# A change to a kernel

A Trainium2 kernel in Tile. Each change is traced through the code before it is run; then its result is given, and at the end why.

## The inputs

From the reference program:

~~~python
kernel_name = 'mk_decoder_preln_d1_seqx_r4_23ee3c'
~~~

The reference program's inputs, by name, type and shape:

~~~text
x: float32 [4, 512, 512]
ctx_512: float32 [4, 512, 128]
L0_attn_weight_qkv: float32 [3072, 512]
L0_attn_weight_proj: float32 [512, 2048]
L0_ffn_gate_w: float32 [8, 512]
L0_ffn_w1: float32 [8, 352, 512]
L0_ffn_w2: float32 [8, 352, 512]
L0_ffn_w3: float32 [8, 512, 352]
L0_ffn_sw1: float32 [704, 512]
L0_ffn_sw2: float32 [704, 512]
L0_ffn_sw3: float32 [512, 704]
~~~

## The kernel

This version passes the check below. Parts that the changes do not touch are left out, as marked.

~~~python
from contextlib import ExitStack
import concourse.bass as bass
import concourse.tile as tile
from concourse import mybir
from concourse.masks import make_causal_mask, make_identity
from concourse._compat import with_exitstack
F32 = mybir.dt.float32
BF16 = mybir.dt.bfloat16
AF = mybir.ActivationFunctionType
ALU = mybir.AluOpType
AX = mybir.AxisListType
PSUM = bass.MemoryType.PSUM
P = 128
B, S, HID = 4, 512, 512
NT = S // P
NC = HID // P
NKV, QPG, D = 4, 4, 128
XKV, XG, XD = 8, 4, 16
E, I = 8, 352
IS = 2 * I
# ... lines 21 to 26 stand in the diff
MASK = -3.0e38
@with_exitstack
def decoder_kernel(
    ctx: ExitStack,
# ... lines 31 to 43 left out
):
    nc = tc.nc
    const = ctx.enter_context(tc.tile_pool(name="const", bufs=1))
    xpool = ctx.enter_context(tc.tile_pool(name="xpool", bufs=1))
    small = ctx.enter_context(tc.tile_pool(name="small", bufs=4))
    ident = const.tile([P, P], F32, tag="ident", name="ident")
# ... lines 50 to 55 left out
    nc.gpsimd.affine_select(
# ... lines 57 to 59 left out
        fill=0.0,
        base=0,
        pattern=[[1, P]],
# ... lines 63 to 65 left out
    nc.gpsimd.iota(
        column,
        pattern=[[1, P]],
# ... lines 69 to 72 left out
    back = const.tile([P, TT], F32, tag="back", name="back")
    nc.gpsimd.iota(
        back,
        pattern=[[1, TT]],
        base=-TT,
# ... lines 78 to 80 left out
    rownum = const.tile([P, 1], F32, tag="rownum", name="rownum")
    nc.gpsimd.iota(
        rownum,
        pattern=[[0, 1]],
        base=0,
# ... lines 86 to 103 stand in the diff
    )
    mhalf = const.tile([P, NT], F32, tag="mhalf", name="mhalf")
    nc.gpsimd.memset(mhalf, -0.5)
    before = const.tile([P, E, E], F32, tag="before", name="before")
    nc.gpsimd.memset(before, 1.0)
    nc.gpsimd.affine_select(
        out=before,
        in_=before,
        compare_op=ALU.is_gt,
        fill=0.0,
        base=0,
        pattern=[[1, E], [-1, E]],
        channel_multiplier=0,
    )
    pinned_mm, pinned = True, False
# ... lines 119 to 131 left out
    xb = [xpool.tile([P, NT, HID], F32, tag=f"x{b}", name=f"x{b}") for b in range(B)]
    def norm_parts(b, dst, vector, gpsimd, engine):
        mv = small.tile([P, NT, 2], F32, tag="mv", name=f"mv{b}")
        def moments(s):
            st = small.tile([P, 6], F32, tag="st", name=f"st{b}_{s}")
            vector.bn_stats(st, xb[b][:, s, :])
            vector.bn_aggr(mv[:, s, :], st)
        rstd = small.tile([P, NT], F32, tag="rstd", name=f"rstd{b}")
# ... lines 140 to 158 stand in the diff
    late_pj = ctx.enter_context(ExitStack())
    pj = late_pj.enter_context(tc.tile_pool(name="proj", bufs=1, side="right"))
    late_wp = ctx.enter_context(ExitStack())
    wp = late_wp.enter_context(tc.tile_pool(name="wattn", bufs=1))
# ... lines 163 to 169 left out
    def five(tag, name, parts=(1,) * 5):
        t = wp.tile([P, 5 * S], F32, tag=tag, name=name)
        ends = [S * sum(parts[:k]) for k in range(len(parts) + 1)]
# ... lines 173 to 191 left out
    def prepare(n):
        b, kv = divmod(n, XKV)
        q, k = heads(cqTs[n % NB]), heads(ckTs[n % NB])
        r = (kv % 2) * 64
        if n >= NB:
            sync.dma_start(q[:, XD, :], rows0)
        for h in range(XG):
            sync.dma_start(
                q[h, 0:XD, :], cxnT[r + h * XD : r + (h + 1) * XD, kv // 2, :]
            )
            sync.dma_start(k[h, 0:XD, :], ctxT[kv * XD : (kv + 1) * XD, :])
    with ExitStack() as ph:
        p2 = ph.enter_context(tc.tile_pool(name="a2", bufs=2))
        ps = ph.enter_context(tc.tile_pool(name="aps", bufs=2, space=PSUM))
# ... lines 206 to 210 left out
        for g in range(NKV):
# ... lines 212 to 216 left out
            wqk.append(t)
            if g == 0:
                for c in range(NC):
                    nc.sync.dma_start(wv[:, c], wqkv_v[:, c, :, (QPG + 1) * D :])
            t = pj.tile([P, QPG, HID], F32, tag=f"wpr{g}", name=f"wpr{g}")
            nc.sync.dma_start(
                t,
                wprojT[g * QPG * D : (g + 1) * QPG * D].rearrange(
                    "(h p) d -> p h d", p=P
                ),
            )
            wpr.append(t)
            if g + 1 < B:
# ... lines 230 to 243 stand in the diff
            xns[0], parts = [], []
            def moments(s):
                st = small.tile([P, 6], F32, tag="st", name=f"fst{s}")
                mv = small.tile([P, 2], F32, tag="fmv", name=f"fmv{s}")
                rstd = small.tile([P, 1], F32, tag="frstd", name=f"frstd{s}")
                vector.bn_stats(st, xb[0][:, s, :])
                vector.bn_aggr(mv, st)
                vector.tensor_scalar(rstd, mv[:, 1:2], EPS, None, ALU.add)
                nc.gpsimd.tensor_tensor(rstd, rstd, mhalf[:, 0:1], ALU.pow)
# ... lines 253 to 259 stand in the diff
                xns[0].append(xn)
            moments(0)
            for s in range(1, NT):
                moments(s)
                apply(s - 1)
            apply(NT - 1)
# ... lines 266 to 272 stand in the diff
        def product(name, operands, done):
            held = []
            def job(k, lhsT, rhs):
                if k == 0:
                    held.append(ps.tile([P, S], F32, tag="mm", name=name))
                tensor.matmul(
                    held[0], lhsT=lhsT, rhs=rhs, start=k == 0, stop=k == len(operands) - 1
                )
                if k == len(operands) - 1:
                    done(held[0])
            return [
                lambda k=k, o=o: job(k, *(o() if callable(o) else o))
# ... lines 285 to 296 stand in the diff
                        (
                            xnTs[b][:, c, s * P : (s + 1) * P],
                            wv[:, c].rearrange("p g d -> p (g d)"),
                        )
                        for c in range(NC)
                    ],
# ... lines 303 to 308 stand in the diff
                    kT = p2.tile([P, S], F32, tag="kT", name=f"kT{b}_{g}")
                    nc.scalar.copy(kT, t)
                    kTs[b, g] = kT
                else:
                    qT = p2.tile([P, S], F32, tag="qT", name=f"qT{b}_{g}_{h}", bufs=3)
                    nc.scalar.mul(qT, t, QSCALE)
                    qTs[b, g, h] = qT
            return product(
                f"pq{b}_{g}_{h}",
                [(wqk[g][:, c, h * D : (h + 1) * D], xnTs[b][:, c, :]) for c in range(NC)],
                done,
            )
        def output(b, g):
            jobs = []
            for s in range(NT if b < B - 1 else 1):
                xs = xb[b][:, s, :]
                jobs += product(
                    f"pj{b}_{g}_{s}",
                    [
                        (outs[b, g][h][:, s * P : (s + 1) * P], wpr[g][:, h, :])
                        for h in range(QPG)
                    ],
                    lambda t, xs=xs: nc.vector.tensor_tensor(xs, t, xs, ALU.add),
                )
            return jobs
# ... lines 334 to 340 stand in the diff
                n = (i + 1) * P
                sc = ps.tile([P, S], F32, tag="sc", name=f"sc{b}_{g}_{h}_{i}")
                tensor.matmul(
                    sc[:, :n], lhsT=qT[:, i * P : n], rhs=kT[:, :n], start=True, stop=True
                )
                nc.vector.tensor_tensor(
                    sc[:, i * P : n], sc[:, i * P : n], maskf, ALU.add
                )
                nc.vector.tensor_reduce(
# ... lines 350 to 356 stand in the diff
                    accum_out=sm[:, i : i + 1],
                )
# ... lines 359 to 398 stand in the diff
        for s, count in enumerate((20, 8, 9, 4)):
            keep_busy(count)
            turn(0, s)
# ... lines 402 to 410 stand in the diff
                turn_tokens(s, xns[B][s], t)
        def claim_queries():
            nonlocal cqTs
# ... lines 414 to 418 left out
        def claim_values():
            nonlocal rows0, rows1
            *some, t = five("wqk2", "cv", (2, 2, 1))
            vpad.extend(v.rearrange("p (s k d) -> p s k d", s=NT, k=XKV) for v in some)
# ... lines 423 to 438 left out
        early = {
# ... lines 440 to 447 left out
            (3, 1): [lambda: clear_values(0), ones],
            (3, 2): [lambda: clear_values(1)],
            (3, 3): [lambda: pad_values(0)],
# ... lines 451 to 526 stand in the diff
    gate = fpool.tile([P, NC, E], F32, tag="gate", name="gate")
    HALF = P // 2
    late_sh = ctx.enter_context(ExitStack())
    def open_shared():
        nonlocal sh, sw12, swl, sw3, hT
        sh = late_sh.enter_context(tc.tile_pool(name="shared", bufs=1, side="right"))
        sw12 = sh.tile([P, NC, 2, IS - HALF], F32, tag="sw12", name="sw12")
        swl = sh.tile([P, NC, 2, HALF], F32, tag="swl", name="swl")
        sw3 = sh.tile([P, NI, HID], F32, tag="sw3", name="sw3")
        hT = [sh.tile([P, S], F32, tag=f"hT{j}", name=f"shT{j}") for j in range(NI)]
        w12 = [w.rearrange("(c p) i -> p c i", p=P) for w in (sw1T, sw2T)]
        moves = []
        for j in range(NI - 1):
            cols = slice(j * P, (j + 1) * P)
# ... lines 541 to 548 left out
    def group(jobs, bank, name, operands, done):
        held = []
        for k, (lhsT, rhs) in enumerate(operands):
            def job(k=k, lhsT=lhsT, rhs=rhs):
                if k == 0:
                    held.append(bank(name))
                tensor.matmul(
                    held[0], lhsT=lhsT, rhs=rhs, start=k == 0, stop=k == len(operands) - 1
                )
                if k == len(operands) - 1:
                    done(held[0])
# ... lines 560 to 567 left out
    def shared_jobs(b, bank):
        jobs = []
        fn = fnTs[b]
        for j in range(NI - 1):
            sl = []
            def gate_(t, j=j, sl=sl):
                sl.append(sh.tile([P, S], F32, tag="sl", name=f"sl{b}_{j}", bufs=2))
# ... lines 575 to 589 left out
        def both(t):
            sl = sh.tile([P, S], F32, tag="sl", name=f"sl{b}_l", bufs=2)
# ... lines 592 to 617 left out
        return jobs
    with ExitStack() as ph:
        p1 = ph.enter_context(tc.tile_pool(name="c1", bufs=1))
        p2 = ph.enter_context(tc.tile_pool(name="c2", bufs=2))
        ps = ph.enter_context(tc.tile_pool(name="cps", bufs=1, space=PSUM))
        NU = B * XKV
        xn, *more = five("wqk3", "cxn", (4, 1))
        xn = xn.rearrange("p (s d) -> p s d", s=NT)
        for b in range(2, B):
            more.append(p1.tile([P, S], F32, tag=f"ctx{b}", name=f"ctx{b}"))
        for b in range(1, B):
            load_context(b, more[b - 1])
        sync.dma_start(gate, gateT.rearrange("(c p) e -> p c e", p=P))
        def single(name):
# ... lines 632 to 637 stand in the diff
                lambda s=s: turn_tokens(s, xn[:, s, :], single(f"tx{b}_{s}"))
                for s in range(NT)
            ]
        nmxs = {}
        def row_maxima(n, step, mm, tag="s1"):
            q, k = cqTs[n % NB], ckTs[n % NB]
            s, gp = divmod(step, 2)
            if step == 0:
                nmxs[n] = p2.tile([P, NT, XG], F32, tag="nmx", name=f"cnmx{n}")
            scs = [
                ps.tile([P, S], F32, tag=tag, name=f"s1_{n}_{step}_{i}", bufs=3)
# ... lines 649 to 680 left out
        def weights(n, step, mm, tag="s2"):
            q, k = cqTs[n % NB], ckTs[n % NB]
            t, gp = step // 2, 1 - step % 2
            scs = [
                ps.tile([P, S], F32, tag=tag, name=f"s2_{n}_{step}_{i}", bufs=3)
# ... lines 686 to 716 left out
        def take(n, po):
# ... lines 718 to 720 left out
        def add_heads(n, oT):
            b, kv = divmod(n, XKV)
            t = single(f"to{n}")
            for s in range(NT):
                tensor.transpose(quarter(t, s), oT[:, s * P : (s + 1) * P], ident)
            t = t.rearrange("p (s g d) -> p s g d", s=NT, d=32)
            rs = p2.tile([P, NT, XG], F32, tag="rs", name=f"crs{n}")
            vector.reciprocal(rs, t[:, :, :, XD])
            o = p2.tile([P, NT, XG, XD], F32, tag="o", name=f"co{n}")
            vector.tensor_tensor(
                o,
                t[:, :, :, 0:XD],
                rs.unsqueeze(3).to_broadcast([P, NT, XG, XD]),
                ALU.mult,
            )
            xs = xb[b][:, :, kv * 64 : (kv + 1) * 64]
            gpsimd.tensor_tensor(xs, xs, o.rearrange("p s g d -> p s (g d)"), ALU.add)
        def route(b):
# ... lines 739 to 744 stand in the diff
                t = single(f"tf{b}_{s}")
                for c in range(NC):
                    tensor.transpose(quarter(t, c), xn[:, s, c * P : (c + 1) * P], ident)
                scalar.copy(
                    fnTs[b][:, :, s * P : (s + 1) * P],
                    t.rearrange("p (c d) -> p c d", c=NC),
                )
                if s == NT - 1:
                    sync.dma_start(
                        normed[b * S : (b + 1) * S].rearrange("(s p) d -> p s d", p=P), xn
                    )
            return parts, [lambda s=s: tokens(s) for s in range(NT)]
        def logits(b, bank, then):
            held = []
            def part(s):
                if s == 0:
                    t = bank(f"lg{b}")[:, 0 : NT * E]
                    held.append(t.rearrange("p (s e) -> p s e", e=E))
                for c in range(NC):
                    tensor.matmul(
                        held[0][:, s, :],
                        lhsT=fnTs[b][:, c, s * P : (s + 1) * P],
                        rhs=gate[:, c, :],
                        start=c == 0,
                        stop=c == NC - 1,
                    )
                if s == NT - 1:
                    then(held[0])
            return [lambda s=s: part(s) for s in range(NT)]
# ... lines 774 to 782 stand in the diff
            def exp():
                vector.tensor_reduce(mx, lg, AX.X, ALU.max)
                vector.tensor_tensor(
                    pb, lg, mx.unsqueeze(2).to_broadcast([P, NT, E]), ALU.subtract
                )
                scalar.activation(pb, pb, AF.Exp)
            def divide():
                vector.tensor_reduce(mx, pb, AX.X, ALU.add)
                vector.reciprocal(mx, mx)
                vector.tensor_tensor(
                    pb, pb, mx.unsqueeze(2).to_broadcast([P, NT, E]), ALU.mult
                )
                vector.tensor_copy(probs[:, these, :], pb)
# ... lines 796 to 798 left out
            def count():
# ... lines 800 to 809 left out
        def bank(name):
            tag = "fill" if busy else spare[0]
            spare.append(spare.pop(0))
            return ps.tile([P, S], F32, tag=tag, name=name, bufs=3 if tag == "s2" else 1)
        jobs, fill, po, last, oT = [], [], None, None, None
# ... lines 815 to 832 left out
        moments, turn = [], []
        pinned = True
# ... lines 835 to 839 left out
        for i in range(0, LAG, 2):
            n, step = divmod(i, 8)
            mm = []
# ... lines 843 to 850 left out
        for i in range(LAG, NU * 8):
            n, step = divmod(i, 8)
# ... lines 853 to 884 left out
                nextpo = ps.tile([P, S], F32, tag="po", name=f"cpo{m}")
# ... lines 886 to 909 left out
        for i in range(NU * 8 - LAG, NU * 8, 2):
            m, mstep = divmod(i, 8)
            mm = []
# ... lines 913 to 920 left out
            if mstep == 0:
                po = ps.tile([P, S], F32, tag="po", name=f"cpo{m}")
            last = (m, po, ws[1] + ws[0], mstep // 2)
# ... lines 924 to 933 left out
        parts, tokens = route(B - 1)
# ... lines 935 to 939 left out
        parts = logits(B - 1, single, lambda lg: chosen.extend(choose(B - 1, lg)))
# ... lines 941 to 949 left out
        pinned = pinned_mm = False
    late_wp.close()
    wall = ctx.enter_context(tc.tile_pool(name="wall", bufs=1))
    w1all = wall.tile([P, E, NC, I], F32, tag="w1all", name="w1all")
    w2all = wall.tile([P, E, NC, I], F32, tag="w2all", name="w2all")
    slots, gains = [], []
    with ExitStack() as ph:
        ps = ph.enter_context(tc.tile_pool(name="dps", bufs=1, space=PSUM))
        pd = ph.enter_context(ExitStack())
        p2 = pd.enter_context(tc.tile_pool(name="d2", bufs=1))
# ... lines 960 to 963 left out
        for d in range(1, TT):
            nc.tensor.matmul(
                pos[:, d:, :],
                lhsT=ones16,
                rhs=sel[:, : TT - d, :],
                start=False,
                stop=d == TT - 1,
            )
        tot = ps.tile([P, E], F32, tag="tot", name="tot")
        for d in range(TT):
            nc.tensor.matmul(
                tot, lhsT=ones16, rhs=sel[:, d, :], start=d == 0, stop=d == TT - 1
# ... lines 976 to 982 stand in the diff
        ahead = p2.tile([P, E, E], F32, tag="ahead", name="ahead")
        nc.vector.tensor_tensor(
            ahead, before, ntile.unsqueeze(1).to_broadcast([P, E, E]), ALU.mult
        )
        first = p2.tile([P, E], F32, tag="first", name="first")
        nc.vector.tensor_reduce(first, ahead, AX.X, ALU.add)
        end = p2.tile([P, E], F32, tag="end", name="end")
# ... lines 990 to 999 stand in the diff
        slot = p2.tile([P, TT, E], F32, tag="slot", name="slot")
        nc.vector.tensor_tensor(
            slot, pos, first.unsqueeze(1).to_broadcast([P, TT, E]), ALU.add
        )
        for k in range(2):
            mine = p2.tile([P, TT, E], F32, tag="mine", name=f"mine{k}")
            nc.vector.scalar_tensor_tensor(
                mine, ranks, float(k), slot, ALU.is_equal, ALU.mult
            )
            at = p2.tile([P, TT], F32, tag="at", name=f"at{k}")
            nc.vector.tensor_reduce(at, mine, AX.X, ALU.add)
            t = fpool.tile([P, TT], I32, tag=f"slots{k}", name=f"slots{k}")
            nc.vector.tensor_copy(t, at)
# ... lines 1013 to 1016 left out
            t = fpool.tile([P, TT], F32, tag=f"gains{k}", name=f"gains{k}")
            nc.vector.tensor_reduce(t, mine, AX.X, ALU.add)
            gains.append(t)
        TT2 = 2 * TT
        both = p2.tile([P, TT2], I32, tag="both", name="both")
        for k in range(2):
            nc.vector.tensor_copy(both[:, k * TT : (k + 1) * TT], slots[k])
        parts = []
        for op, value in ((ALU.bitwise_and, P - 1), (ALU.arith_shift_right, 7)):
            i = p2.tile([P, TT2], I32, tag=f"i{value}", name=f"i{value}")
            nc.vector.tensor_scalar(i, both, value, None, op)
            f = p2.tile([P, TT2], F32, tag=f"f{value}", name=f"f{value}")
            nc.vector.tensor_copy(f, i)
# ... lines 1030 to 1036 stand in the diff
            in_tile = p2.tile([P, TT, NTILE], BF16, tag="in_tile", name=f"in_tile{k}")
# ... lines 1038 to 1044 stand in the diff
            nc.vector.tensor_tensor(
                at_place,
                column.unsqueeze(1).to_broadcast([P, TT, P]),
                place[:, half].unsqueeze(2).to_broadcast([P, TT, P]),
                ALU.is_equal,
            )
            nc.vector.tensor_scalar(nums[:, :, 0], in_tile, rownum, None, ALU.mult)
            nc.vector.tensor_tensor(
                nums[:, :, 1],
                in_tile,
                back.unsqueeze(2).to_broadcast([P, TT, NTILE]),
                ALU.mult,
# ... lines 1057 to 1093 left out
        def gather_rows(t):
            xg = rx.tile([P, HID], F32, tag="xg", name=f"xg{t}", bufs=4)
            nc.gpsimd.indirect_dma_start(
                out=xg,
                out_offset=None,
                in_=normed,
                in_offset=bass.IndirectOffsetOnAxis(ap=picked[:, t : t + 1], axis=0),
            )
            xgs[t] = xg
        def turn_rows(t, ps, bufs=2):
            xT = rx.tile([P, NC, P], F32, tag="xT", name=f"xT{t}")
            bank = ps.tile([P, NC, P], F32, tag="t", name=f"xt{t}", bufs=bufs)
            for c in range(NC):
                tensor.transpose(bank[:, c, :], xgs[t][:, c * P : (c + 1) * P], ident)
            nc.scalar.copy(xT, bank)
            xTs[t] = xT
        jobs = shared_jobs(
            B - 1, lambda name: ps.tile([P, S], F32, tag="fill", name=name, bufs=4)
        )
        for job in jobs[:-12]:
# ... lines 1114 to 1119 left out
        for job in jobs[-12:]:
            job()
    late_sh.close()
    rows = out.rearrange("b s d -> (b s) d")
    with ExitStack() as ph:
        wl = ph.enter_context(tc.tile_pool(name="wall3", bufs=1, side="right"))
        p2 = ph.enter_context(tc.tile_pool(name="r2", bufs=2))
        ps = ph.enter_context(tc.tile_pool(name="rps", bufs=2, space=PSUM))
# ... lines 1128 to 1133 left out
        def owner_of(t):
            loads, (e,) = nc.values_load_multi_w_load_instructions(
                owner[0:1, t : t + 1],
                engines=[mybir.EngineType.PE],
                min_val=0,
                max_val=E - 1,
                skip_runtime_bounds_check_because="a count of at most E - 1 by its minimum",
                bass_reorder=False,
            )
            for i in loads:
                tc.keep_in_program_order(i)
            return e
        def project(t, e, w, tag):
            h = ps.tile([P, I], F32, tag=tag, name=f"{tag}_{t}")
            for c in range(NC):
                tensor.matmul(
                    h,
                    lhsT=xTs[t][:, c, :],
                    rhs=w[:, e, c, :],
                    start=c == 0,
                    stop=c == NC - 1,
                )
            return h
        def turn_hidden(t, hm):
            ht = ps.tile([P, len(IC), P], F32, tag="ht", name=f"ht{t}", bufs=1)
            for ic, (i0, m) in enumerate(IC):
                tensor.transpose(ht[:m, ic, :], hm[:, i0 : i0 + m], ident)
            hT = p2.tile([P, len(IC), P], F32, tag="hT", name=f"hT{t}")
            nc.vector.tensor_copy(hT[:, 0:2, :], ht[:, 0:2, :])
            nc.vector.tensor_copy(hT[: I - 256, 2, :], ht[: I - 256, 2, :])
            return hT
        def leave(t, e, hT):
            y = ps.tile([P, HID], F32, tag="y", name=f"y{t}", bufs=1)
            for ic, (_, m) in enumerate(IC):
                tensor.matmul(
                    y,
                    lhsT=hT[:m, ic, :],
                    rhs=w3all[:m, e, ic, :],
                    start=ic == 0,
                    stop=ic == len(IC) - 1,
                )
            yo = p2.tile([P, HID], F32, tag="yo", name=f"yo{t}")
            nc.scalar.activation(yo, y, AF.Copy, scale=gain[:, t : t + 1])
            nc.gpsimd.indirect_dma_start(
                out=rows,
                out_offset=bass.IndirectOffsetOnAxis(ap=picked[:, t : t + 1], axis=0),
                in_=yo,
                in_offset=None,
                bounds_check=B * S - 1,
                oob_is_err=False,
                compute_op=ALU.add,
            )
# ... lines 1186 to 1193 stand in the diff
            sl = p2.tile([P, I], F32, tag="sl", name=f"sl{t}")
            nc.scalar.activation(sl, h1, AF.Silu)
# ... lines 1196 to 1202 stand in the diff
            nc.vector.tensor_tensor(hm, h2, sl, ALU.mult)
            late.append((t, e, hm))
            turned += [(u, o, turn_hidden(u, hm)) for u, o, hm in now[1:]]
            for some in turned:
                leave(*some)
# ... lines 1208 to 1213 stand in the diff
    L0_attn_weight_qkv,
    L0_attn_weight_proj,
    L0_ffn_gate_w,
    L0_ffn_w1,
# ... lines 1218 to 1222 left out
):
# ... lines 1224 to 1241 left out
    for name, a in laid.items():
        a = np.ascontiguousarray(a)
        arrays[f"in_{name}"] = a
        args.append(
            nc.dram_tensor(
# ... lines 1247 to 1249 left out
    args.append(nc.dram_tensor("out_0", (B, S, HID), F32, kind="ExternalOutput").ap())
# ... lines 1251 to 1254 left out
~~~

## The check

Each version is built for the chip and then run in the instruction-level simulator with its race detector on. The run must end, and the outputs must be finite and agree with the reference within bounds. A version can fail by a data race, a semaphore race, a deadlock, NaN or inf, wrong values, a read of memory that it has not written, or a refusal by the build. The simulator fills memory that was never written with NaN and refuses most reads of bytes that still belong to an earlier tile. Tile gives a tile its slot at its first write; tiles of one tag take their slots in the order in which the code first writes them, while other ready work may be reordered; a deadlock over slots is found when the kernel is built. The race detector takes semaphore waits and drains, with what follows from them, as order. Queue order serves between TensorE's matmuls and transposes, except in the row-tile case below; on another engine it does not order a compute instruction's write after an earlier compute instruction's read, whatever the distance. It also counts as data races, when nothing orders them, two engines on one PSUM bank and 32-partition quadrant, reads included; two matmuls from different row tiles of one tiling mode into one bank and quadrant; and two Pool instructions in which different Q7 cores both read or both write the same 16 partitions, the cores being counted from each operand's start partition. A wait on an engine's compute instruction covers its earlier compute instructions. Most reads of SBUF or PSUM bytes last written under another tensor's name are refused, padding included.

## Change 1, to the kernel above

~~~diff
--- before.py
+++ after.py
@@ -21,6 +21,7 @@
 NI = -(-IS // P)
 TT = B * NT
 NTILE = (2 * B * S + E * (P - 1)) // P
+COMMON = NTILE - 2
 I32 = mybir.dt.int32
 IC = [(0, 128), (128, 128), (256, 96)]
 EPS = 1e-5
@@ -86,18 +87,18 @@
         channel_multiplier=1,
         allow_small_or_imprecise_dtypes=True,
     )
-    mults = const.tile([P, E, TT], F32, tag="mults", name="mults")
+    mults = const.tile([P, TT], F32, tag="mults", name="mults")
     nc.gpsimd.iota(
         mults,
-        pattern=[[0, E], [P, TT]],
+        pattern=[[P, TT]],
         base=0,
         channel_multiplier=0,
         allow_small_or_imprecise_dtypes=True,
     )
-    tileno = const.tile([P, NTILE, E], F32, tag="tileno", name="tileno")
+    tileno = const.tile([P, NTILE], F32, tag="tileno", name="tileno")
     nc.gpsimd.iota(
         tileno,
-        pattern=[[1, NTILE], [0, E]],
+        pattern=[[1, NTILE]],
         base=0,
         channel_multiplier=0,
         allow_small_or_imprecise_dtypes=True,
@@ -140,19 +141,23 @@
         def scale():
             vector.tensor_scalar(rstd, mv[:, :, 1], EPS, None, ALU.add)
             gpsimd.tensor_tensor(rstd, rstd, mhalf, ALU.pow)
-        def apply():
-            for s in range(NT):
-                engine.tensor_scalar(
-                    dst(s),
-                    xb[b][:, s, :],
-                    mv[:, s, 0:1],
-                    rstd[:, s : s + 1],
-                    ALU.subtract,
-                    ALU.mult,
-                )
-        return [lambda s=s: moments(s) for s in range(NT)] + [scale, apply]
+        def apply(s):
+            engine.tensor_scalar(
+                dst(s),
+                xb[b][:, s, :],
+                mv[:, s, 0:1],
+                rstd[:, s : s + 1],
+                ALU.subtract,
+                ALU.mult,
+            )
+        return (
+            [lambda s=s: moments(s) for s in range(NT)]
+            + [scale]
+            + [lambda s=s: apply(s) for s in range(NT)]
+        )
     QSCALE = float(1.0 / D**0.5)
-    OFF = [0, 128, 384, 768]
+    Q = 32
+    CELL = [0, 4, 7, 9]
     fpool = ctx.enter_context(tc.tile_pool(name="ffn", bufs=1))
     dram = ctx.enter_context(tc.tile_pool(name="dram", bufs=1, space=bass.MemoryType.DRAM))
     normed = dram.tile([B * S + 1, HID], F32, tag="normed", name="normed")
@@ -230,14 +235,11 @@
                 nc.sync.dma_start(
                     xb[g + 1], x[g + 1].rearrange("(s p) d -> p s d", p=P)
                 )
-        xns, xnTs, vs, kTs, qTs, outs = {}, {}, {}, {}, {}, {}
+        xns, xnTs, vs, v4s, kTs, qTs, turned, outs = {}, {}, {}, {}, {}, {}, {}, {}
         def norm(b, name):
+            xns[b] = []
             def inputs(s):
-                if s == 0:
-                    xns[b] = [
-                        p2.tile([P, HID], F32, tag="xn", name=f"{name}_{s}", bufs=4)
-                        for s in range(NT)
-                    ]
+                xns[b].append(p2.tile([P, HID], F32, tag="xn", name=f"{name}_{s}"))
                 return xns[b][s]
             return norm_parts(b % B, inputs, vector, nc.gpsimd, vector)
         def norm_first():
@@ -253,7 +255,7 @@
                 parts.append((mv, rstd))
             def apply(s):
                 mv, rstd = parts[s]
-                xn = p2.tile([P, HID], F32, tag="xn", name=f"xn0_{s}", bufs=4)
+                xn = p2.tile([P, HID], F32, tag="xn", name=f"xn0_{s}")
                 vector.tensor_scalar(
                     xn, xb[0][:, s, :], mv[:, 0:1], rstd, ALU.subtract, ALU.mult
                 )
@@ -266,7 +268,7 @@
         def turn(b, s):
             if s == 0:
                 xnTs[b] = p2.tile([P, NC, S], F32, tag="xnT", name=f"xnT{b}", bufs=1)
-            t = ps.tile([P, NC, P], F32, tag="t", name=f"xt{b}_{s}")
+            t = ps.tile([P, NC, P], F32, tag="mm", name=f"xt{b}_{s}")
             for c in range(NC):
                 tensor.transpose(t[:, c, :], xns[b][s][:, c * P : (c + 1) * P], ident)
             nc.scalar.copy(xnTs[b][:, :, s * P : (s + 1) * P], t)
@@ -285,12 +287,17 @@
                 for k, o in enumerate(operands)
             ]
         def values(b):
-            jobs, vs[b] = [], {}
+            jobs = []
+            vs[b] = dram.tile([NKV, Q, S // Q, D], F32, tag=f"vs{b}", name=f"vs{b}")
             for s in range(NT):
                 def done(t, s=s):
-                    v = p2.tile([P, NKV, D], F32, tag="v", name=f"v{b}_{s}", bufs=5)
-                    nc.scalar.copy(v.rearrange("p g d -> p (g d)"), t)
-                    vs[b][s] = v
+                    v = p2.tile([P, HID], F32, tag="xn", name=f"v{b}_{s}")
+                    nc.scalar.copy(v, t)
+                    for k in range(P // Q):
+                        nc.sync.dma_start(
+                            vs[b][:, :, s * (P // Q) + k, :].rearrange("g r d -> r g d"),
+                            v[k * Q : (k + 1) * Q].rearrange("r (g d) -> r g d", g=NKV),
+                        )
                 jobs += product(
                     f"pv{b}_{s}",
                     [
@@ -303,6 +310,11 @@
                     done,
                 )
             return jobs
+        def spread(b, g):
+            v4 = p2.tile([P, S // Q, D], F32, tag="v4", name=f"v4_{b}_{g}", bufs=1)
+            for a in range(P // Q):
+                nc.sync.dma_start(v4[a * Q : (a + 1) * Q], vs[b][g])
+            v4s[b, g] = v4
         def project(b, g, h):
             def done(t):
                 if h == QPG:
@@ -334,7 +346,16 @@
         def scores(u):
             b, g, h = u
             qT, kT = qTs.pop(u), kTs[b, g]
-            pr = p2.tile([P, 10 * P], F32, tag="pr", name=f"pr{b}_{g}_{h}")
+            pr = [
+                p2.tile(
+                    [P, (i + 1) * P],
+                    F32,
+                    tag=f"pr{i}",
+                    name=f"pr{b}_{g}_{h}_{i}",
+                    bufs=PRB[i],
+                )
+                for i in range(NT)
+            ]
             nmx = small.tile([P, NT], F32, tag="nmx", name=f"nmx{b}_{g}_{h}")
             sm = small.tile([P, NT], F32, tag="sm", name=f"sm{b}_{g}_{h}")
             def part(i):
@@ -350,7 +371,7 @@
                     nmx[:, i : i + 1], sc[:, :n], AX.X, ALU.max, negate=True
                 )
                 nc.scalar.activation(
-                    pr[:, OFF[i] : OFF[i] + n],
+                    pr[i],
                     sc[:, :n],
                     AF.Exp,
                     bias=nmx[:, i : i + 1],
@@ -359,40 +380,50 @@
             def divide():
                 rs = small.tile([P, NT], F32, tag="rs", name=f"rs{b}_{g}_{h}")
                 vector.reciprocal(rs, sm)
-                for j in range(NT):
-                    w = pr[:, OFF[j] : OFF[j] + (j + 1) * P]
-                    nc.vector.tensor_scalar(w, w, rs[:, j : j + 1], None, ALU.mult)
-            return pr, [lambda i=i: part(i) for i in range(NT)], divide
-        def attend(u, pr):
-            b, g, h = u
-            prT = p2.tile([P, NT, S], F32, tag="prT", name=f"prT{b}_{g}_{h}", bufs=1)
-            def part(i):
-                t = ps.tile([P, NC, P], F32, tag="t", name=f"tp{b}_{g}_{h}_{i}")
-                for j in range(i + 1):
-                    tensor.transpose(
-                        t[:, j, :], pr[:, OFF[i] + j * P : OFF[i] + (j + 1) * P], ident
+                for i in range(NT):
+                    vector.tensor_scalar(pr[i], pr[i], rs[:, i : i + 1], None, ALU.mult)
+            def turn_blocks():
+                if h == 0:
+                    turned[b, g] = p2.tile(
+                        [P, QPG, 10, P], F32, tag="prT", name=f"prT{b}_{g}", bufs=1
                     )
-                copy = nc.scalar.copy if i == 1 else nc.vector.tensor_copy
-                copy(prT[:, : i + 1, i * P : (i + 1) * P], t[:, : i + 1, :])
-            def last():
-                po = ps.tile([P, S], F32, tag="po", name=f"po{b}_{g}_{h}")
-                for j in range(NT):
+                to = turned[b, g][:, h]
+                for i in range(NT):
+                    for j in range(0, i + 1, 2):
+                        c = CELL[j] + i - j
+                        n = min(2, i + 1 - j)
+                        step = 3 if j == 0 else 1
+                        vector.transpose(
+                            to[:, c : c + step * (n - 1) + 1 : step, :],
+                            pr[i][:, j * P : (j + n) * P],
+                        )
+            return [lambda i=i: part(i) for i in range(NT)], divide, turn_blocks
+        def attend(b, g):
+            w, v4 = turned.pop((b, g)), v4s.pop((b, g))
+            po = ps.tile([P, P // Q, QPG, NT, Q], F32, tag="po", name=f"po{b}_{g}", bufs=1)
+            for n in range(S // Q):
+                j, k = divmod(n, P // Q)
+                for a in range(P // Q):
+                    rows = slice(a * Q, (a + 1) * Q)
                     tensor.matmul(
-                        po[:, j * P :],
-                        lhsT=vs[b][j][:, g, :],
-                        rhs=prT[:, j, j * P :],
-                        start=j == 0,
-                        stop=j == NT - 1,
+                        po[:, a, :, j:, :],
+                        lhsT=v4[rows, n, :],
+                        rhs=w[rows, :, CELL[j] : CELL[j] + NT - j, k * Q : (k + 1) * Q],
+                        start=n == 0,
+                        stop=n == S // Q - 1,
                     )
+            for h in range(QPG):
                 o = pj.tile([P, S], F32, tag="oT", name=f"oT{b}_{g}_{h}", bufs=NKV * QPG)
-                nc.scalar.copy(o, po)
+                nc.scalar.copy(
+                    o.rearrange("p (i a r) -> p a i r", i=NT, r=Q), po[:, :, h]
+                )
                 outs.setdefault((b, g), []).append(o)
-            return [lambda i=i: part(i) for i in range(NT)] + [last]
         units = [(b, g, h) for b in range(B) for g in range(NKV) for h in range(QPG)]
         pinned = True
         norm_first()
         pinned = False
-        idle = ps.tile([P, S], F32, tag="po", name="idle")
+        idle = ps.tile([P, P // Q, QPG, NT, Q], F32, tag="po", name="idle", bufs=1)
+        idle = idle[:, 0].rearrange("p h i r -> p (h i r)")
         def keep_busy(count):
             for _ in range(count):
                 tensor.transpose(idle[:, 0:P], ident, ident)
@@ -402,9 +433,9 @@
         keep_busy(5)
         for job in project(0, 0, QPG) + project(0, 0, 0):
             job()
-        waiting, ahead, held, norms = values(0), [], None, []
+        waiting, ahead, norms = values(0), [], []
         def enter_tile(s):
-            t = ps.tile([P, S], F32, tag="t", name=f"tx0_{s}")
+            t = ps.tile([P, S], F32, tag="mm", name=f"tx0_{s}")
             if s < 0:
                 turn_context(0, t)
             else:
@@ -451,76 +482,75 @@
         }
         for _ in range(2):
             waiting.pop(0)()
-        for n, u in enumerate(units + [None]):
-            between, turns = [lambda: None] * NT, []
-            take = 4 if u is not None else len(waiting)
-            vals = []
-            if u is not None:
-                b, g, h = u
-                pr, between, divide = scores(u)
-                if (b, g) == (0, 0):
-                    take = (6, 8, 0, 0)[h]
-                elif h == QPG - 1 and g < NKV - 1 and n > 12:
-                    take = 0
-                if b > 0 and (g, h) == (0, 0):
-                    vals = values(b)
-                    waiting[:0] = vals[:NC]
-                    del vals[:NC]
-                if b == B - 1 and g * QPG + h > 10:
-                    turns = [(lambda s: lambda: enter_tile(s))(g * QPG + h - 12)]
-                if (g, h) == (1, 0):
-                    norms = norm(b + 1, f"xn{b + 1}")
-                if h + 1 < QPG:
-                    ahead = project(b, g, h + 1)
-                elif g + 1 < NKV:
-                    ahead = project(b, g + 1, QPG) + project(b, g + 1, 0)
-                elif b + 1 < B:
-                    turns = [lambda s=s: turn(b + 1, s) for s in range(NT)]
-            room = [1, 1, 1, 1, 1, 1, 0, 2] if held else [1, 1, 1, 1, 0, 0, 0, 0]
-            total = min(take, len(waiting)) + len(ahead) + (8 if turns and b + 1 < B else 0)
-            for k in (1, 2, 0, 3, 7, 5, 4) * 2:
-                room[k] += sum(room) < total
-            for k in (5, 4, 0, 3, 2, 1) * 2:
-                room[k] -= sum(room) > total and room[k] > 0
-            steps = attend(*held) if held else []
-            for k in range(2 * NT):
-                if k < NT:
-                    between[k]()
-                    if turns:
-                        turns.pop(0)()
-                        if not turns and b + 1 < B:
-                            ahead = project(b + 1, 0, QPG) + project(b + 1, 0, 0)
-                elif steps:
-                    steps.pop(0)()
-                for _ in range(room[k]):
-                    late = k == NT - 1 and g == NKV - 1 and h == QPG - 1 and ahead
-                    some = waiting if late and waiting else ahead or waiting
-                    if some:
-                        some.pop(0)()
-            for job in ahead:
-                job()
-            ahead = []
-            for step in steps:
-                step()
-            if u is not None:
-                pinned = True
-                divide()
-                if norms:
-                    norms.pop(0)()
-                pinned = False
-                if b == B - 1:
-                    for job in early.get((g, h), []):
-                        job()
-            else:
-                prepare(0)
-            if held:
-                b_, g_, h_ = held[0]
-                if h_ == QPG - 1 and (b_, g_) != (B - 1, NKV - 1):
-                    waiting += output(b_, g_)
-            for job in vals:
-                job()
-            held = (u, pr) if u is not None else None
-        assert not waiting
+        PRB = [2, 2, 1, 1]
+        LAST = (2, 3, 3, 2)
+        def quota(b, g, h):
+            if b == 0:
+                return ((5, 5, 4, 0) if g == 0 else (3, 5, 5, 3))[h]
+            if b < B - 1 or g == 0:
+                return ((3, 7, 6, 4) if g == 0 else (3, 6, 6, 4))[h]
+            return LAST[h]
+        for n, u in enumerate(units):
+            b, g, h = u
+            between, divide, turn_blocks = scores(u)
+            turns = []
+            if b > 0 and (g, h) == (0, 0):
+                waiting[:0] = values(b)
+            if b == B - 1 and g * QPG + h > 10:
+                turns = [(lambda s: lambda: enter_tile(s))(g * QPG + h - 12)]
+            if (g, h) == (1, 0):
+                norms = norm(b + 1, f"xn{b + 1}")
+            if h + 1 < QPG:
+                ahead = project(b, g, h + 1)
+            elif g + 1 < NKV:
+                ahead = project(b, g + 1, QPG) + project(b, g + 1, 0)
+            elif b + 1 < B:
+                turns = [lambda s=s: turn(b + 1, s) for s in range(NT)]
+            whole = len(turns) == NT
+            some = waiting[: quota(b, g, h)]
+            del waiting[: len(some)]
+            def fill(count):
+                for _ in range(count):
+                    if whole and some or not ahead:
+                        jobs = some
+                    else:
+                        jobs = ahead
+                    if jobs:
+                        jobs.pop(0)()
+            for k in range(NT):
+                between[k]()
+                if turns:
+                    turns.pop(0)()
+                    if whole and 0 < k < NT - 1:
+                        pinned = True
+                        norms.pop(0)()
+                        pinned = False
+                    if whole and not turns:
+                        ahead = project(b + 1, 0, QPG) + project(b + 1, 0, 0)
+                if not whole or k == NT - 1:
+                    fill(1)
+            if h == 0 and n > 0:
+                b_, g_, _ = units[n - 1]
+                attend(b_, g_)
+                waiting += output(b_, g_)
+                if g > 0:
+                    spread(b, g)
+            fill(len(ahead) + len(some))
+            pinned = True
+            divide()
+            turn_blocks()
+            if len(norms) > 2 or norms and b == B - 1 and g * QPG + h > 12:
+                norms.pop(0)()
+            pinned = False
+            if (g, h) == (0, 2):
+                spread(b, 0)
+            if b == B - 1:
+                for job in early.get((g, h), []):
+                    job()
+        for job in waiting:
+            job()
+        prepare(0)
+        attend(B - 1, NKV - 1)
         last_outs = [outs[B - 1, g] for g in range(NKV)]
     probs = fpool.tile([P, TT, E], F32, tag="probs", name="probs")
     ranks = fpool.tile([P, TT, E], F32, tag="ranks", name="ranks")
@@ -632,6 +662,8 @@
             return ps.tile([P, S], F32, tag="s1", name=name, bufs=3)
         def enter(b):
             parts = norm_parts(b, lambda s: xn[:, s, :], vector, gpsimd, gpsimd)
+            apply = parts[NT + 1 :]
+            parts[NT + 1 :] = [lambda: [job() for job in apply]]
             return parts + [lambda: pad_values(b)], [
                 lambda: turn_context(b, single(f"tc{b}"))
             ] + [
@@ -739,6 +771,8 @@
             parts = norm_parts(
                 b, lambda s: xn[:, s, :], vector, gpsimd, vector if b == B - 1 else gpsimd
             )
+            apply = parts[NT + 1 :]
+            parts[NT + 1 :] = [lambda: [job() for job in apply]]
             def tokens(s):
                 if s == 0:
                     fnTs[b] = sh.tile([P, NC, S], F32, tag="fnT", name=f"fnT{b}")
@@ -774,9 +808,9 @@
         def choose(b, lg):
             full = [P, NT, E, E]
             mx = small.tile([P, NT], F32, tag="gmx", name=f"gmx{b}")
-            pb = small.tile([P, NT, E], F32, tag="pb", name=f"pb{b}")
-            gt = small.tile(full, F32, tag="gt", name=f"gt{b}", bufs=1)
-            ge = small.tile(full, F32, tag="ge", name=f"ge{b}", bufs=1)
+            pb = p1.tile([P, NT, E], F32, tag="pb", name=f"pb{b}", bufs=2)
+            gt = p1.tile(full, F32, tag="gt", name=f"gt{b}")
+            ge = p1.tile(full, F32, tag="ge", name=f"ge{b}")
             mine = pb.unsqueeze(3).to_broadcast(full)
             theirs = pb.unsqueeze(2).to_broadcast(full)
             these = slice(b * NT, (b + 1) * NT)
@@ -976,7 +1010,10 @@
             )
         full = p2.tile([P, E, TT], F32, tag="full", name="full")
         nc.vector.tensor_tensor(
-            full, tot.unsqueeze(2).to_broadcast([P, E, TT]), mults, ALU.is_gt
+            full,
+            tot.unsqueeze(2).to_broadcast([P, E, TT]),
+            mults.unsqueeze(1).to_broadcast([P, E, TT]),
+            ALU.is_gt,
         )
         ntile = p2.tile([P, E], F32, tag="ntile", name="ntile")
         nc.vector.tensor_reduce(ntile, full, AX.X, ALU.add)
@@ -990,10 +1027,15 @@
         nc.vector.tensor_tensor(end, first, ntile, ALU.add)
         past = p2.tile([P, NTILE, E], F32, tag="past", name="past")
         nc.vector.tensor_tensor(
-            past, tileno, end.unsqueeze(1).to_broadcast([P, NTILE, E]), ALU.is_ge
+            past,
+            tileno.unsqueeze(2).to_broadcast([P, NTILE, E]),
+            end.unsqueeze(1).to_broadcast([P, NTILE, E]),
+            ALU.is_ge,
         )
         whose = p2.tile([P, NTILE], F32, tag="whose", name="whose")
         nc.vector.tensor_reduce(whose, past, AX.X, ALU.add)
+        whole = fpool.tile([P, NTILE], I32, tag="whole", name="whole")
+        nc.vector.tensor_copy(whole, whose)
         owner = fpool.tile([P, NTILE], I32, tag="owner", name="owner")
         nc.vector.tensor_scalar(owner, whose, float(E - 1), None, ALU.min)
         nc.vector.tensor_scalar(first, first, float(P), None, ALU.mult)
@@ -1030,7 +1072,6 @@
             parts.append(f)
         place, tile_ = parts
         pick = ps.tile([P, 5, NTILE], F32, tag="pick", name="pick")
-        tiles = tileno[:, :, 0]
         for k in range(2):
             half = slice(k * TT, (k + 1) * TT)
             at_place = p2.tile([P, TT, P], BF16, tag="at_place", name=f"at_place{k}")
@@ -1038,7 +1079,7 @@
             nums = p2.tile([P, TT, 5, NTILE], BF16, tag="nums", name=f"nums{k}")
             nc.vector.tensor_tensor(
                 in_tile,
-                tiles.unsqueeze(1).to_broadcast([P, TT, NTILE]),
+                tileno.unsqueeze(1).to_broadcast([P, TT, NTILE]),
                 tile_[:, half].unsqueeze(2).to_broadcast([P, TT, NTILE]),
                 ALU.is_equal,
             )
@@ -1186,8 +1227,8 @@
         BEHIND = 4
         pinned_mm = True
         late = []
-        for t in range(NTILE):
-            if t + 3 < NTILE:
+        for t in range(COMMON):
+            if t + 3 < COMMON:
                 gather_rows(t + 3)
             e = owner_of(t)
             h1 = project(t, e, w1all, "h1")
@@ -1196,7 +1237,7 @@
             count = 0 if t < BEHIND else 2 if len(late) > 1 and t % 4 == 0 and t > 8 else 1
             now, late = late[:count], late[count:]
             turned = [(u, o, turn_hidden(u, hm)) for u, o, hm in now[:1]]
-            if 1 < t + 1 < NTILE:
+            if 1 < t + 1 < COMMON:
                 turn_rows(t + 1, ps)
             h2 = project(t, e, w2all, "h2")
             hm = p2.tile([P, I], F32, tag="hm", name=f"hm{t}", bufs=BEHIND + 2)
@@ -1208,6 +1249,32 @@
         for u, o, hm in late:
             leave(u, o, turn_hidden(u, hm))
         pinned_mm = False
+        _, (w,) = nc.values_load_multi_w_load_instructions(
+            whole[0:1, COMMON : COMMON + 1],
+            engines=[
+                mybir.EngineType.PE,
+                mybir.EngineType.Activation,
+                mybir.EngineType.DVE,
+                mybir.EngineType.Pool,
+                mybir.EngineType.SP,
+            ],
+            min_val=0,
+            max_val=E,
+            skip_runtime_bounds_check_because="a count of at most E",
+        )
+        with tc.If(w < E):
+            for t in range(COMMON, NTILE):
+                gather_rows(t)
+            for t in range(COMMON, NTILE):
+                turn_rows(t, ps)
+                e = owner_of(t)
+                h1 = project(t, e, w1all, "h1")
+                sl = p2.tile([P, I], F32, tag="sl", name=f"sl{t}")
+                nc.scalar.activation(sl, h1, AF.Silu)
+                h2 = project(t, e, w2all, "h2")
+                hm = p2.tile([P, I], F32, tag="hm", name=f"hm{t}", bufs=BEHIND + 2)
+                nc.vector.tensor_tensor(hm, h2, sl, ALU.mult)
+                leave(t, e, turn_hidden(t, hm))
 def kernel(
     x,
     ctx_512,
~~~

### Trace

1. Hunks in order.
- `COMMON = NTILE - 2`; NTILE = (4096 + 1016)//128 = 39, so COMMON = 37.
- `mults` becomes [P, 16] and `tileno` [P, 39], broadcast at their uses.
- `apply` is split per tile; `OFF` gives way to `Q`, `CELL`.
- `xn` takes the pool's 2 slots and also holds the `v` tiles; tag "t" becomes "mm".
- Values go through DRAM `vs{b}` and return as `v4`.
- `pr` becomes four tiles; VectorE transposes into `prT`; `attend` runs in four row tiles into a 4-bank `po`.
- The unit loop has new quotas.
- `enter` and `route` regroup `apply`; `pb`, `gt`, `ge` move to `p1`.
- `whole` is added, and the last two expert tiles go under `tc.If`.

2. Do the PSUM banks fit in phase A? `po` is 4·4·4·32 fp32 = 8 KiB, 4 banks with `bufs=1`; "mm" takes 2 and "sc" 2. The total is 8, the printed tags' limit, and `idle` shares the `po` slot.

3. Is the new transpose the right one? A VectorE transpose works on independent 32×32 blocks, as the Trainium skill's VectorE page states. So `to[a*32+r, cell, k*32+c]` holds the weight of query a·32+c for key j·128+k·32+r. For i=3, j=0: c=3, n=2, step 3, cells 3 and 6. CELL[1]+2 = 6, correct. For i=3, j=2: c=8, step 1, cells 8 and 9; CELL[3]+0 = 9. For i=0: c=0, n=1. All ten cells are written once per head.

4. Does `attend` read matching keys? `vs[b][:, :, s*4+k, :]` receives rows k·32..k·32+31 of value tile s, so n = 4s+k. `spread` repeats [32, 16, 128] into four partition groups. At n=0 the rhs is [32, 4, 4, 32] and the output one full bank; at n=5, j=1, cells 4..6 go to `po[:, a, :, 1:, :]`; at n=15 cell 9 goes to i=3. The copy `"p (i a r) -> p a i r"` places query i·128+a·32+r.

5. Do row tiles collide in one bank? `po[:, a]` starts at a·2048 bytes, so each row tile has a bank to itself, and `start=n == 0` covers all 512 columns of that bank. This follows the Trainium skill's PSUM page, which forbids different row tiles in one bank. `idle` writes bank 0 in full-array mode, in an earlier owner of the slot; only a=0 follows there, at the same row start.

6. Are all values stored before `spread(b, 0)` at h=2? For b=0, 2 jobs go first, then 5+5+4 = 16 in all. For b>0, 3+7+6 = 16 from the front of `waiting`. Each unit ends with `fill(len(ahead) + len(some))`, which empties both lists. Every `vs` byte is written before its read under the same DRAM tile.

7. Do `v4` and `prT`, one slot each, cycle? In unit (b, g, 0), `attend` of the previous group precedes `spread(b, g)` and `turn_blocks`. At (1,0,0) `attend(0,3)` runs, and `spread(1,0)` follows at (1,0,2). The final `attend(3,3)` uses the `v4` of (3,3,0). The old reader always comes first in code.

8. `xn` with two slots. `norm_first` writes four tiles before any `turn`, so `apply(2)` on VectorE must await the transposes of `turn(0, 0)`. Those need only xn0_0 on TensorE, with the copy on ScalarE, neither behind `apply(2)`; reordering between engines resolves it. Later `norms` has 9 entries, 7 popped at unit ends (1,0) to (2,2). In (3,3), turn 0 and turn 1 precede `apply(2)`, turn 2 precedes `apply(3)`. For b=3, units 13 and 14 pop the last two, and units 14 and 15 read them.

9. Can three "mm" products be open at once with two slots? Output groups before the last batch have 16 jobs. For b=0, group g≥1 consumes 5+5+3 = 13 after its `attend`, leaving 3 for the next h=0. At the end of (0,3,3), `pj0_2_3` has one of four matmuls issued. Then `waiting[:0] = values(b)` puts 16 jobs ahead of its rest. In (1,0,0) three jobs of `pv1_0` run, leaving that open too. In (1,0,1) the first `ahead` job opens `pq1_0_2`, a third tile.

10. Does that lock? `pq1_0_2` needs a slot; the last matmul of `pv1_0` comes later in code. That matmul is no first write and its operands are ready, so a scheduler free to move ready work issues it and frees the slot. `pj0_2_3` can likewise finish. If `pinned_mm` holds TensorE strictly to program order here, the third tile waits for something behind it. The wrapper that consumes `pinned_mm` is left out, so the printed lines leave this open.

11. Do other units add to it? Leftovers at the ends of b=1 and b=2 are 6 and 9, so an open product precedes the values insertion again, with the same condition. In b=3, `enter_tile` runs at k=0 before any `ahead` job, giving two tiles at most.

12. Is space near a limit? Phase A loses 4 KiB of `xn`, 10 of `v`, 3.5 of `pr`; it gains 12 for `prT` and 8 for `v4`: +2.5 KiB. `const` loses about 1.5 KiB and `small` about 2.5 KiB, so the net is a decrease. `p1` gains about what `small` loses.

13. Is the `If` sound? `whole` is `whose` uncapped; tile 37 is unused exactly when it equals 8, and then tile 38 is too. The loop stops at 37 and gathers only `t + 3 < COMMON`; the block gathers and turns 37 and 38 itself. All five engines load `w`. The block is scheduled as one unit and its names are written inside it. Rebinding `whole` and `turned` happens after their earlier uses.

14. Are residual sums complete? The three jobs left after the last unit are run by `for job in waiting`. `norm(4)` reads `xb[0]` from (3,1) on, long after `output(0, 3)` drains in b=1.

15. Weighing: layout, banks, quotas and DRAM order close. The riskiest new access is the four-row-tile write of `po`, closed by `po[:, a, :, j:, :]` on separate banks. The remaining doubt is the three open "mm" tiles of step 9, a build-time deadlock if TensorE order is rigid. A pass is forecast narrowly, with deadlock the only serious alternative.

Verdict before the run: it passes the check (chance of passing: 57 in 100).

### Result

The version deadlocked.

~~~text
DeadlockException: Deadlock detected!
Tile cq_4370 (needed by I-4424, InstMemset from kernel.py::463) is waiting for a slot of tag 'wqk0' of pool 'wattn' (bufs=1); all of that tag's slots are held by wqk0_120.
Tile ck_4668 (needed by I-4721, InstMemset from kernel.py::463) is waiting for a slot of tag 'wqk1' of pool 'wattn' (bufs=1); all of that tag's slots are held by wqk1_133.
Tile cv_4971 (needed by I-4972, InstMemset from kernel.py::455) is waiting for a slot of tag 'wqk2' of pool 'wattn' (bufs=1); all of that tag's slots are held by wqk2_138.
Tile cxn_5245 (needed by I-5248, InstDMACopy from kernel.py::125) is waiting for a slot of tag 'wqk3' of pool 'wattn' (bufs=1); all of that tag's slots are held by wqk3_143.
Tile pq1_0_2_1557 (needed by I-1558, InstMatmult from kernel.py::125) is waiting for a slot of tag 'mm' of pool 'aps' (bufs=2); all of that tag's slots are held by pj0_2_3_1394, pv1_0_1529.
If the tiles on a line above must be live at the same time, raise bufs= for their tag or give some of them another tag.
  line 1318, in kernel: with tile.TileContext(nc) as tc:
~~~

## Trying a fix

Step 9 found this fault: `pq1_0_2_1557` waits for tag 'mm' (bufs=2) while `pj0_2_3_1394` and `pv1_0_1529` hold both slots. The insertion must follow the unfinished product, and the first quota must grow by its remaining jobs, so that `spread(b, 0)` still follows all sixteen value jobs.

~~~diff
--- before.py
+++ after.py
@@ -495,6 +495,8 @@
             between, divide, turn_blocks = scores(u)
             turns = []
+            unfinished = 0
             if b > 0 and (g, h) == (0, 0):
-                waiting[:0] = values(b)
+                unfinished = len(waiting) % NC
+                waiting[unfinished:unfinished] = values(b)
             if b == B - 1 and g * QPG + h > 10:
                 turns = [(lambda s: lambda: enter_tile(s))(g * QPG + h - 12)]
@@ -508,5 +510,5 @@
                 turns = [lambda s=s: turn(b + 1, s) for s in range(NT)]
             whole = len(turns) == NT
-            some = waiting[: quota(b, g, h)]
+            some = waiting[: unfinished + quota(b, g, h)]
             del waiting[: len(some)]
             def fill(count):
~~~

Every product has four jobs, so the remainder modulo `NC` is exactly the open product's rest. It is 3 at each of the three insertions; the first unit then takes 3 + 3 jobs and the next two 7 + 6, which completes the values. `waiting` and `ahead` hold at most one open product each, within two slots. The later queue drains without running short of needed work. The row-tile writes, narrow buffers and the `If` block remain untested and may hide a second fault. Chance of passing: 77 in 100.

The patched version passed the check.

The run confirms that both waiting fixes together remove the deadlock and that nothing it hid fails the check; the patched version was not run on a chip. The patch cures the fault and keeps the change. It gives up the values' place at the very front and enlarges one unit's share. "the first quota must grow" is too strong: the extra three jobs could also be taken at h=1 or h=2. Neither hunk was tested alone.

## Why change 1 failed

A queue of four-matmul products holds one accumulator slot from a product's first matmul to its last, so while TensorE is held to program order the products open at one time must not outnumber the slots. Tag "mm" has two, and `ahead` opens one product at a time in each unit that has projections. So `waiting` may carry at most one open product into such a unit, and here it carried `pj0_2_3` and `pv1_0`. The rule comes from `product`, which writes its tile at k == 0 and calls `done` at the last k, and from TensorE likely being held to program order by `pinned_mm`. The other four lines of the message name `wattn` tiles, whose last readers are projections of later batches that stand behind the stuck matmul in the code. The patch clears those lines too.

Before the change `waiting[:0] = vals[:NC]` also inserted at the front, but that was safe. The `take` of 4 or 0, and 2 + 6 + 8 = 16 at the start, left the queue at a product's edge after each unit. In the last unit of batches 0 to 2 the `room` counts let eight waiting jobs go instead of four, which is again whole products. The quotas of 3, 5, 6 and 7 ended that.

On a chip. The build stops while the instructions are being ordered, so no program exists and nothing reaches a chip.

The trace in hindsight. Step 9 had the right tiles and counts. Step 10 went wrong in leaning on "a scheduler free to move ready work issues it and frees the slot", and the build refuted that. The printed `pinned_mm, pinned = True, False` sets the flag before phase A, and the first printed clearing is `pinned = pinned_mm = False` at the end of phase C. So the flag likely stands at True throughout the unit loop, although the wrapper that reads it is left out. Step 10 mentions the flag but not its value.

Step 15 then kept as a remaining doubt what step 9 had made certain if that flag holds TensorE to program order. Step 11 correctly gives 6 and 9 leftovers: 6 % 4 = 2 and 9 % 4 = 1 leave a product half issued before the next two insertions too. That made three chances of the same lock, of which the message shows the first.

To carry over. When a change inserts jobs ahead of a queue, check whether the queue's head is a half-issued accumulation that holds a slot, and count the open tiles against `bufs`. Before relying on reordering to free a slot, read the current value of any flag that may pin that engine.
